# Layer-3 input projection: transposes of the split activations moved from TensorE to the sync DMA queue, projection done as split fp16 products, schedule tables retuned

A Trainium2 kernel in raw Bass, reviewed for correctness before it was run.

## The reference

~~~python
import numpy as np
import jax
import jax.numpy as jnp
def _softmax(x, axis=-1):
    return jax.nn.softmax(x, axis=axis)
def _gelu(x):
    return jax.nn.gelu(x, approximate=True)
def _silu(x):
    return jax.nn.silu(x)
def _sigmoid(x):
    return jax.nn.sigmoid(x)
def _layernorm(x, axis=-1, eps=1e-05):
    m = jnp.mean(x, axis=axis, keepdims=True)
    v = jnp.var(x, axis=axis, keepdims=True)
    return (x - m) / jnp.sqrt(v + eps)
def _scatter_add(tgt, idx, src, axis=0):
    return tgt.at[idx].add(src)
def _segment_sum(src, seg, n):
    return jax.ops.segment_sum(src, seg, n)
kernel_name = 'mk_adj_preln_d4_adj_r2_c31503'
def setup_inputs(seed: int=0):
    np.random.seed(seed)
    _w = jnp.asarray
    def _rec_inputs():
        import jax
        import jax.numpy as jnp
        _gk = jax.random.key(seed)
        x = -0.000929 + 1 * jax.random.normal(jax.random.fold_in(_gk, 1), (4096, 128), jnp.float32)
        _a = jax.random.bernoulli(jax.random.fold_in(_gk, 2), 0.00195312, (4096, 4096))
        _a = jnp.logical_or(_a, jnp.swapaxes(_a, -1, -2))
        _a = jnp.logical_or(_a, jnp.eye(4096, dtype=bool))
        _af = _a.astype(jnp.float32)
        adj = _af
        return (x, adj)
    x, adj = _rec_inputs()
    def _L0_gnn_setup():
        import jax, jax.numpy as jnp
        import numpy as np
        N, D = (4096, 128)
        EDGE_PROB = 0.005
        COS_EPS = 1e-08
        key = jax.random.key(seed)
        kx, ka = jax.random.split(key)
        x = jax.random.normal(kx, (N, D), dtype=jnp.float32)
        adj = (jax.random.uniform(ka, (N, N)) < EDGE_PROB).astype(jnp.float32)
        return {'t': jnp.float32(0.0), 'x': x, 'adj': adj, 'alpha': jnp.float32(0.5), 'beta': jnp.float32(1.0)}
    _L0_gnn_all = _L0_gnn_setup()
    _L0_gnn_in = {k: v for k, v in _L0_gnn_all.items() if k in ('t', 'alpha', 'beta')}
    del _L0_gnn_all
    def _L1_gnn_setup():
        import jax, jax.numpy as jnp
        import numpy as np
        N = 4096
        F_IN = 128
        F_OUT = 128
        key = jax.random.key(seed)
        k1, k2, k3, k4, k5 = jax.random.split(key, 5)
        x = jax.random.normal(k1, (N, F_IN), dtype=jnp.float32)
        adj = jax.random.uniform(k2, (N, N), dtype=jnp.float32)
        kernel = jax.random.normal(k3, (F_IN, F_OUT), dtype=jnp.float32) * 0.05
        bias = jax.random.normal(k4, (F_OUT,), dtype=jnp.float32) * 0.05
        beta = jax.random.uniform(k5, (N,), dtype=jnp.float32)
        return {'x': x, 'adj': adj, 'kernel': kernel, 'bias': bias, 'beta': beta}
    _L1_gnn_all = _L1_gnn_setup()
    _L1_gnn_in = {k: v for k, v in _L1_gnn_all.items() if k in ('kernel', 'bias', 'beta')}
    del _L1_gnn_all
    def _L2_gnn_setup():
        import jax, jax.numpy as jnp
        import numpy as np
        N = 8192
        C = 128
        F = 128
        key = jax.random.key(seed)
        k1, k2, k3, k4 = jax.random.split(key, 4)
        X = jax.random.normal(k1, (N, C), dtype=jnp.float32)
        adj = jax.random.uniform(k2, (N, N), dtype=jnp.float32)
        W = jax.random.normal(k3, (C, F), dtype=jnp.float32) * 0.05
        b = jax.random.normal(k4, (F,), dtype=jnp.float32) * 0.05
        return {'X': X, 'adj': adj, 'W': W, 'b': b}
    _L2_gnn_all = _L2_gnn_setup()
    _L2_gnn_in = {k: v for k, v in _L2_gnn_all.items() if k in ('W', 'b')}
    del _L2_gnn_all
    def _L3_gnn_setup():
        import jax, jax.numpy as jnp
        import numpy as np
        EPS = 1e-07
        MAX_TANH = 1.0 - 1e-06
        def _norm(v):
            return jnp.maximum(jnp.linalg.norm(v, axis=-1, keepdims=True), EPS)
        def log_map_zero(y):
            n = _norm(y)
            return jnp.arctanh(jnp.clip(n, 0.0, MAX_TANH)) * y / n
        def exp_map_zero(v):
            n = _norm(v)
            return jnp.tanh(n) * v / n
        def h_add(x, y):
            xy = jnp.sum(x * y, axis=-1, keepdims=True)
            x2 = jnp.sum(x * x, axis=-1, keepdims=True)
            y2 = jnp.sum(y * y, axis=-1, keepdims=True)
            num = (1.0 + 2.0 * xy + y2) * x + (1.0 - x2) * y
            den = 1.0 + 2.0 * xy + x2 * y2
            return num / jnp.maximum(den, EPS)
        def h_mul(x, W):
            return exp_map_zero(log_map_zero(x) @ W)
        key = jax.random.key(seed)
        k1, k2, k3, k4 = jax.random.split(key, 4)
        N, F_IN, F_OUT = (4096, 128, 128)
        x = 0.05 * jax.random.normal(k1, (N, F_IN), dtype=jnp.float32)
        a = (jax.random.uniform(k2, (N, N)) < 0.01).astype(jnp.float32)
        adj = a / jnp.maximum(a.sum(axis=1, keepdims=True), 1.0)
        lim_e = np.sqrt(6.0 / (F_IN + F_IN)) * np.sqrt(2.0)
        lim_l = np.sqrt(6.0 / (2 * F_IN + F_OUT)) * np.sqrt(2.0)
        embed = jax.random.uniform(k3, (F_IN, F_IN), minval=-lim_e, maxval=lim_e, dtype=jnp.float32)
        layer = jax.random.uniform(k4, (2 * F_IN, F_OUT), minval=-lim_l, maxval=lim_l, dtype=jnp.float32)
        embed_bias = jnp.zeros((F_IN,), dtype=jnp.float32)
        layer_bias = jnp.zeros((F_OUT,), dtype=jnp.float32)
        return {'x': x, 'adj': adj, 'embed': embed, 'layer': layer, 'embed_bias': embed_bias, 'layer_bias': layer_bias}
    _L3_gnn_all = _L3_gnn_setup()
    _L3_gnn_in = {k: v for k, v in _L3_gnn_all.items() if k in ('embed', 'layer', 'embed_bias', 'layer_bias')}
    del _L3_gnn_all
    return {'x': x, 'adj': adj, 'L0_gnn_t': _L0_gnn_in['t'], 'L0_gnn_alpha': _L0_gnn_in['alpha'], 'L0_gnn_beta': _L0_gnn_in['beta'], 'L1_gnn_kernel': _L1_gnn_in['kernel'], 'L1_gnn_bias': _L1_gnn_in['bias'], 'L1_gnn_beta': _L1_gnn_in['beta'], 'L2_gnn_W': _L2_gnn_in['W'], 'L2_gnn_b': _L2_gnn_in['b'], 'L3_gnn_embed': _L3_gnn_in['embed'], 'L3_gnn_layer': _L3_gnn_in['layer'], 'L3_gnn_embed_bias': _L3_gnn_in['embed_bias'], 'L3_gnn_layer_bias': _L3_gnn_in['layer_bias']}
def reference(x, adj, L0_gnn_t, L0_gnn_alpha, L0_gnn_beta, L1_gnn_kernel, L1_gnn_bias, L1_gnn_beta, L2_gnn_W, L2_gnn_b, L3_gnn_embed, L3_gnn_layer, L3_gnn_embed_bias, L3_gnn_layer_bias):
    import jax
    import jax.numpy as jnp
    def _L0_gnn_ref(t, x, adj, alpha, beta):
        import jax, jax.numpy as jnp
        import numpy as np
        N, D = (4096, 128)
        EDGE_PROB = 0.005
        COS_EPS = 1e-08
        deg = jnp.clip(adj.sum(axis=1), 1.0)
        dis = deg ** (-0.5)
        adj_norm = dis[:, None] * adj * dis[None, :]
        diffusion = adj_norm @ x - x
        norms = jnp.maximum(jnp.linalg.norm(x, axis=-1), COS_EPS)
        sim = x @ x.T / (norms[:, None] * norms[None, :])
        attn = jax.nn.softmax(beta * sim * adj, axis=1)
        attn = jax.lax.stop_gradient(attn)
        return diffusion + jax.nn.sigmoid(alpha) * (attn @ x - x)
    def _L1_gnn_ref(x, adj, kernel, bias, beta):
        import jax, jax.numpy as jnp
        import numpy as np
        N = 4096
        F_IN = 128
        F_OUT = 128
        inv_deg = 1.0 / (jnp.sum(adj, axis=1) + beta)
        agg = adj @ x + beta[:, None] * x
        out = inv_deg[:, None] * agg @ kernel + bias
        return out
    def _L2_gnn_ref(X, adj, W, b):
        import jax, jax.numpy as jnp
        import numpy as np
        N = 8192
        C = 128
        F = 128
        adj_hat = adj + jnp.eye(adj.shape[0], dtype=adj.dtype)
        d_inv_sqrt = 1.0 / jnp.sqrt(jnp.sum(adj_hat, axis=1))
        adj_norm = adj_hat * d_inv_sqrt[:, None] * d_inv_sqrt[None, :]
        out = adj_norm @ (X @ W) + b
        return jax.nn.relu(out)
    def _L3_gnn_ref(x, adj, embed, layer, embed_bias, layer_bias):
        import jax, jax.numpy as jnp
        import numpy as np
        EPS = 1e-07
        MAX_TANH = 1.0 - 1e-06
        def _norm(v):
            return jnp.maximum(jnp.linalg.norm(v, axis=-1, keepdims=True), EPS)
        def log_map_zero(y):
            n = _norm(y)
            return jnp.arctanh(jnp.clip(n, 0.0, MAX_TANH)) * y / n
        def exp_map_zero(v):
            n = _norm(v)
            return jnp.tanh(n) * v / n
        def h_add(x, y):
            xy = jnp.sum(x * y, axis=-1, keepdims=True)
            x2 = jnp.sum(x * x, axis=-1, keepdims=True)
            y2 = jnp.sum(y * y, axis=-1, keepdims=True)
            num = (1.0 + 2.0 * xy + y2) * x + (1.0 - x2) * y
            den = 1.0 + 2.0 * xy + x2 * y2
            return num / jnp.maximum(den, EPS)
        def h_mul(x, W):
            return exp_map_zero(log_map_zero(x) @ W)
        h = h_mul(x, embed)
        h = h_add(h, embed_bias[None, :])
        neigh = exp_map_zero(adj @ log_map_zero(h))
        out = h_mul(jnp.concatenate((x, neigh), axis=1), layer)
        out = h_add(out, layer_bias[None, :])
        return out
    h = jnp.maximum(_layernorm(x, axis=-1), 0.0)
    x = x + _L0_gnn_ref(L0_gnn_t, h, adj, L0_gnn_alpha, L0_gnn_beta)
    h = jnp.maximum(_layernorm(x, axis=-1), 0.0)
    x = x + _L1_gnn_ref(h, adj, L1_gnn_kernel, L1_gnn_bias, L1_gnn_beta)
    h = jnp.maximum(_layernorm(x, axis=-1), 0.0)
    x = x + _L2_gnn_ref(h, adj, L2_gnn_W, L2_gnn_b)
    h = jnp.maximum(_layernorm(x, axis=-1), 0.0)
    x = x + _L3_gnn_ref(h, adj, L3_gnn_embed, L3_gnn_layer, L3_gnn_embed_bias, L3_gnn_layer_bias)
    return x
_drawn_inputs = setup_inputs
def setup_inputs(seed=0):
    import zlib
    import numpy as np
    out = dict(_drawn_inputs(seed))
    spreads = {'L3_gnn_embed_bias': (0.0, 0.8), 'L3_gnn_layer_bias': (0.0, 0.8)}
    factors = {'L1_gnn_beta': 8.0, 'L3_gnn_embed': 3.164}
    for name, (base, spread) in spreads.items():
        noise = np.random.default_rng([zlib.crc32(name.encode()), seed]).standard_normal(out[name].shape)
        drawn = base * np.exp(spread * noise) if base else spread * noise
        out[name] = jnp.asarray(drawn.astype(out[name].dtype))
    for name, factor in factors.items():
        out[name] = (out[name] * factor).astype(out[name].dtype)
    return out
~~~

## The kernel before

This version passed the check below.

Parts that the change does not touch are left out, as marked.

~~~python
from contextlib import ExitStack
import concourse.bass as bass
from concourse import mybir
F32, F16 = mybir.dt.float32, mybir.dt.float16
U8, U16, F8 = mybir.dt.uint8, mybir.dt.uint16, mybir.dt.float8e4
ALU, ACT = mybir.AluOpType, mybir.ActivationFunctionType
N, D = 4096, 128
P = 128
NB = N // P
NP = NB // 2
BC = 4
NCH = NB // BC
CW = BC * P
HALF = N // 2
NG = 4
GB = NB // NG
RING = 4
PAIRS = NP * NCH
BANKS = 3
DUO_BANKS = 9
CAST_AHEAD = 10
EXTRA_CAST_AT = (40, 72)
SLOTS = 4
UNIT = N // 4
TPU = UNIT // 2 // P
UPC = 4 * BC
SUM_AT = [6, 8, 10, 12, 14]
HD_AT = [7, 9, 11, 13, 15]
LOW_AT = [9, 11, 13, 15]
FILL_AT = [27, 28, 29, 30]
TAIL_AT = [1, 2, 4, 5]
DEGREES_AT = {(4, 8): (0, 4), (6, 8): (4, 7), (7, 4): (7, 8)}
ROOT_AT = {(4, 9): 0, (4, 11): 1, (4, 13): 2, (5, 1): 3, (6, 9): 4, (6, 11): 5, (6, 13): 6,
           (7, 5): 7}
H_SCALE = 4096.0
U_SCALE = 16384.0
A_BYTE = 64.0
A_VALUE = 2.0
E_SHIFT = 10.0
LN_EPS, COS_EPS, EPS = 1e-5, 1e-8, 1e-7
MAX_TANH = 1.0 - 1e-6
QUARTERS = ([(0, q) for q in range(7)] + [(1, q) for q in range(7)] + [(0, 7), (1, 7)]
            + [(c, q) for c in range(2, NCH) for q in range(8)])
QUARTERS_0 = ([(c, q) for q4 in ((0, 1, 2, 3), (4, 5), (6, 7)) for c in (0, 1) for q in q4]
              + [(c, q) for c in range(2, NCH) for q in range(8)])
QUARTERS_3 = ([(c, q) for q4 in ((0, 1, 2, 3), (4, 5)) for c in (0, 1, 2) for q in q4]
              + [(3, q) for q in range(4)] + [(c, q) for c in (0, 1, 2) for q in (6, 7)]
              + [(3, q) for q in range(4, 8)]
              + [(c, q) for c in range(4, NCH) for q in range(8)])
W_0 = [15, 22, 29, 36, 43, 50, 57, 64]
W_1 = [15, 21, 27, 33, 40, 48, 56, 64]
W_AFTER = (W_0, W_1, [15, 20, 29, 35, 46, 51, 61, 67], [24, 26, 33, 35, 42, 49, 57, 64])
T_AFTER = ((), (), [20, 25, 37, 41, 53, 57, 69, 73], ())
V_AFTER = tuple([t + 1 for t in ts] for ts in T_AFTER)
def program(nc, x_in, adj, alpha, beta, l1_kernel, l1_bias, l1_beta, l2_w, l2_b, embed, layer,
            embed_bias, layer_bias, out):
    ctx = ExitStack()
    with ctx:
        def sb(name, shape, dt=F32):
            return ctx.enter_context(nc.sbuf_tensor(name, shape, dt))
        def sem(name):
            return ctx.enter_context(nc.semaphore(name))
        ds = bass.ds
# ... lines 64 to 67 left out
        LO, HI = 0, 1
# ... lines 69 to 79 left out
        e_parts = sb("e_parts", [P, 2, RING, CW], F16)
        agg_sb = ez[:, 0, :]
        hf = ez[:, 1, :].rearrange("p (b f) -> p b f", f=D)
        g_f = ez[:, 2:4, :].rearrange("p a (b f) -> p (a b) f", f=D)
        ep = e_parts[:, :, :, :].rearrange("p a r n -> p (a r n)")
        hs = ep[:, 0:2 * CW].rearrange("p (b r f) -> p b r f", r=2, f=D)
        v0 = ep[:, 2 * CW:6 * CW].bitcast(F32).rearrange("p (b f) -> p b f", f=D)
        act_junk = ep[:, 6 * CW:8 * CW].bitcast(F32).rearrange("p (b f) -> p b f", f=D)
        tmp = bytes8[:, 0, :].bitcast(F32).rearrange("p (b f) -> p b f", f=D)
        ht_sb = bytes8[:, 1, :].bitcast(F32)
        h0f = adj_t[:, :, (NCH - 1) * CW:].bitcast(F32).rearrange("p c (t f) -> p c t f", t=2)
        u0f = adj_t[:, :, 5 * CW:6 * CW].bitcast(F32).rearrange("p c (t f) -> p c t f", t=2)
        att_sb = sb("att_sb", [P, BC, D + 1])
        kernel_sb = sb("kernel_sb", [D, D])
        w_sb = sb("w_sb", [D, D])
        embed_top = sb("embed_top", [D, 2, D])
        layer_bot_sb = sb("layer_bot_sb", [D, D])
        layer_bot = layer_bot_sb[:, :]
        ident32_sb = sb("ident32_sb", [P, P])
# ... lines 99 to 112 left out
        mv0 = sb("mv0", [P, NB, 2])
        small = sb("small", [P, 4, BC])
        rec, ve, rs, nb = (small[:, n, :] for n in range(4))
        PB = 2 * BC
        hyp = att_sb[:, :, :].rearrange("p b f -> p (b f)")[:, 0:26 * PB].rearrange(
            "p (n b) -> p n b", b=PB)
        (n_h, l_h, v_sq, n_v, v_y, a_c, b_c, at_n, at_o, at_t, at_u, at_l, at_w, th_q, th,
         th_a, th_x, x2, a_sq, n_a, n_h2, cat_sq, n_cat, tq, h2_sq, r_a) = (
            hyp[:, n, :] for n in range(26))
        ps_s = ctx.enter_context(nc.psum_tensor("ps_s", [P, 4, CW], F32))
        ps_acc = ctx.enter_context(nc.psum_tensor("ps_acc", [P, 2, CW], F32))
        ps_t = ctx.enter_context(nc.psum_tensor("ps_t", [P, 2, CW], F32))
        score_banks = (ps_s[:, 0:2, :], ps_s[:, 2:4, :], ps_t[:, :, :])
        def bank_of(p):
            return p % 2 if p < DUO_BANKS else p % BANKS
        stage4 = stage[:, :, :].rearrange("p a (b n) -> p (a b) n", b=2)
        bytes4 = bytes8[:, :, :].rearrange("p a (b n) -> p (a b) n", b=2)
        def unit_of(n):
            return n // UPC * BC + n % BC, n % UPC // BC
        att_acc = ps_acc[:, :, :].rearrange("p k (b f) -> p (k b) f", b=2)
        w_out = ps_s[:, 0, :].rearrange("p (b f) -> p b f", f=D)
        w_out2 = ps_s[:, :, :].rearrange("p (a r) (b f) -> p a r b f", r=2, f=D)
        prep_out2 = ps_s[:, 2:4, :].rearrange("p a (b r f) -> p (a b) r f", b=2, r=2)
        names = ("params_in stored cast_done ident_ok sig_e col_ok stats_ok "
                 "rstd_ok scale_ok relu_ok hi_ok sq_ok norm_ok split0_ok u_ok ut_ps "
                 "ut_hi_ok ut_ok s_done z_done exp_done ehi_done elo_done e_used acc_free "
                 "pow_in pow_ok hd_sum hd_hi hd_ok agg_done agg_out agg_turned w_done l_stats "
                 "l_rstd l_scale l_relu l_split ht_ps ht_out prep_done bias_in hw_out x_done "
                 "h_sq_in n_h_ok v_sq_in n_v_ok h2_sq_in n_h2_ok a_sq_in n_a_ok cat_sq_in "
                 "n_cat_ok tanh_in tanh_out ln_in ln_out h2_ok v_ok v_out split_g diag_hi diag_ok "
                 "x_less x_att").split()
        adj_in = [sem(f"adj_in{n}") for n in range(SLOTS)]
        adj_turned = [sem(f"adj_turned{n}") for n in range(SLOTS)]
        x_loaded = [sem(f"x_loaded{n}") for n in range(NG)]
        (params_in, stored, cast_done, ident_ok, sig_e, col_ok, stats_ok,
         rstd_ok, scale_ok, relu_ok, hi_ok, sq_ok, norm_ok, split0_ok, u_ok, ut_ps,
         ut_hi_ok, ut_ok, s_done, z_done, exp_done, ehi_done, elo_done, e_used, acc_free,
         pow_in, pow_ok, hd_sum, hd_hi, hd_ok, agg_done, agg_out, agg_turned, w_done, l_stats,
         l_rstd, l_scale, l_relu, l_split, ht_ps, ht_out, prep_done, bias_in, hw_out, x_done,
         h_sq_in, n_h_ok, v_sq_in, n_v_ok, h2_sq_in, n_h2_ok, a_sq_in, n_a_ok, cat_sq_in,
         n_cat_ok, tanh_in, tanh_out, ln_in, ln_out, h2_ok, v_ok, v_out, split_g, diag_hi,
         diag_ok, x_less, x_att) = (
            sem(n) for n in names)
        adj_rows = adj.rearrange("(c p t) n -> p c t n", p=P, t=2)
        x_view = x_in.rearrange("(c p t) f -> p c t f", p=P, t=2)
        out_view = out.rearrange("(c p t) f -> p c t f", p=P, t=2)
        N_PARAMS = 12
        def parts_of(buf):
            return h_c if buf else h_a[:, :, :, 0:D]
        PAIR = slice(0, PB)
# ... lines 163 to 170 left out
        def _(sp):
# ... lines 172 to 185 left out
                                       bytes4[:, n % SLOTS, :].bitcast(U16)
                                       ).then_inc(adj_turned[n % SLOTS], 16)
            for n in range(SLOTS):
                load_unit(n)
            for n in range(UPC * NCH):
                sp.wait_ge(cast_done, n + 1)
                if n + SLOTS < UPC * NCH:
                    load_unit(n + SLOTS)
                turn_unit(n)
            with sp.Fori(0, NCH) as m:
                sp.wait_ge(x_done, m + 1)
                sp.dma_start(out_view[:, ds(2 * m, 2), :, :], pairs(x[:, ds(BC * m, BC), :])
                             ).then_inc(stored, 16)
            sp.wait_ge(stored, 16 * NCH)
        @block.gpsimd
        def _(pool):
            g = nc.gpsimd
            g.memset(ident16[:, :], 0.0).then_inc(ident_ok, 1)
            g.memset(ident16x2[:, :], 0.0).then_inc(ident_ok, 1)
            g.memset(ident32, 0.0).then_inc(ident_ok, 1)
# ... lines 206 to 210 left out
            g.memset(half, 0.5).then_inc(ident_ok, 1)
            g.memset(h_a[:, :, LO, D:D + 2], 0.0).then_inc(ident_ok, 1)
            g.memset(h_a[:, :, HI, D:D + 2], 1.0).then_inc(ident_ok, 1)
            pool.wait_ge(ident_ok, 10)
            def power(col, e):
# ... lines 216 to 222 left out
            def high_h(q):
                pool.wait_ge(relu_ok, q + 1)
                dst = h_a[:, BC * q:BC * (q + 1), :, 0:D].rearrange(
                    "p (c t) r f -> p c t r f", t=2)
                g.tensor_copy(dst[:, :, :, HI, :], h0f[:, 2 * q:2 * q + 2]).then_inc(hi_ok, 1)
            def low_h(q):
                pool.wait_ge(hi_ok, q + 1)
                dst = h_a[:, BC * q:BC * (q + 1), :, 0:D].rearrange(
                    "p (c t) r f -> p c t r f", t=2)
                g.tensor_tensor(dst[:, :, :, LO, :], h0f[:, 2 * q:2 * q + 2], dst[:, :, :, HI, :],
                                ALU.subtract).then_inc(split0_ok, 1)
            def high_pair(p):
                pool.wait_ge(exp_done, p + 1)
                if p >= 2:
                    pool.wait_ge(e_used, 2 * p - 2)
                for at in (2 * p % RING, 2 * p % RING + 1):
                    g.tensor_copy(e_parts[:, HI, at, :], ez[:, at, :]).then_inc(ehi_done, 1)
            def root_degree(c):
                pool.wait_ge(pow_in, 1 if c < 4 else 2 if c < 7 else 3)
                power(dis[:, BC * c:BC * (c + 1)], neg_half).then_inc(pow_ok, 1)
            rstd0(0)
# ... lines 244 to 276 left out
            power(d2, neg_half).then_inc(pow_ok, 1)
            def rstd(at):
                pool.wait_ge(l_stats, at + 1)
                power(ve, neg_half).then_inc(l_rstd, 1)
            def root(src, dst, ready, done, count):
                pool.wait_ge(ready, count)
# ... lines 283 to 285 left out
            with pool.Fori(0, NCH) as m:
                rstd(m)
                pool.wait_ge(l_relu, m + 1)
                g.tensor_tensor(x[:, ds(BC * m, BC), :], x[:, ds(BC * m, BC), :],
                                l1_bias_bc.unsqueeze(1).broadcast_to([P, BC, D]), ALU.add
                                ).then_inc(bias_in, 1)
            with pool.Fori(0, NCH) as m:
                rstd(NCH + m)
            def root_h(m, par):
                root(sq_h[:, ds(BC * m, BC)], of_chunk(n_h, par), h_sq_in, n_h_ok, m + 1)
            def root_v(at, par):
                root(of_chunk(v_sq, par), of_chunk(n_v, par), v_sq_in, n_v_ok, at + 1)
            def roots_of_pair(i):
# ... lines 299 to 325 left out
        def _(act):
            a = nc.scalar
            one = lambda v: v.rearrange("(a n) -> a n", a=1).broadcast_to([P, v.shape[0]])
            for dst, src in ((alpha_c, one(alpha)), (beta_c, one(beta)),
# ... lines 330 to 333 left out
                             (eb_bc, one(embed_bias)), (lb_bc, one(layer_bias))):
                act.dma_start(dst, src).then_inc(params_in, 16)
            act.dma_start(l1b.rearrange("p (c t) -> p c t", t=2),
                          l1_beta.rearrange("(c p t) -> p c t", p=P, t=2)).then_inc(params_in, 16)
            def cast_unit(n):
                rows, cq = unit_of(n)
                act.wait_ge(adj_in[n % SLOTS], (n // SLOTS + 1) * 16)
                if n >= SLOTS:
                    act.wait_ge(adj_turned[n % SLOTS], n // SLOTS * 16)
                a.activation(bytes4[:, n % SLOTS, :], stage4[:, n % SLOTS, :], ACT.Copy,
                             scale=A_BYTE, accum_out=deg_parts[:, rows, cq:cq + 1]
                             ).then_inc(cast_done, 1)
            def relu_quarter(q):
                if q % 2 == 0:
                    act.wait_ge(scale_ok, q + 2)
                for k in range(BC * q, BC * (q + 1)):
                    last = a.activation(h0f[:, k // 2, k % 2, :], x[:, k, :], ACT.Relu,
                                        bias=nb0[:, k:k + 1], scale=rs0[:, k:k + 1])
                last.then_inc(relu_ok, 1)
            def put_ut(q):
                act.wait_ge(ut_ps, q + 1)
                a.activation(u_t[:, HI, CW * q:CW * (q + 1)], ps_t[:, q % 2, :], ACT.Copy
                             ).then_inc(ut_hi_ok, 1)
            def exp_pair(p):
                act.wait_ge(z_done, p + 1)
                if p >= 2:
                    act.wait_ge(elo_done, 2 * (p - 1))
                at = 2 * p % RING
                a.activation(ez[:, at:at + 2, :], score_banks[bank_of(p)], ACT.Exp, scale=beta_s,
                             bias=shift_c).then_inc(exp_done, 1)
            def high_hd(m):
                act.wait_ge(pow_ok, NCH)
                act.wait_ge(hd_sum, m + 1)
                hd = hd_of(m)
                for b in range(BC):
# ... lines 369 to 385 left out
            relu_quarter(5)
            act.wait_ge(params_in, 16 * N_PARAMS)
            a.activation(e_alpha, alpha_c, ACT.Exp, scale=-1.0).then_inc(sig_e, 1)
            cast_unit(5)
            put_ut(2)
# ... lines 391 to 393 left out
            cast_unit(7)
            act.wait_ge(col_ok, 2)
            exp_pair(0)
            relu_quarter(7)
# ... lines 398 to 421 left out
            for p in range(9, PAIRS):
                exp_pair(p)
                for _ in range(2 if p in EXTRA_CAST_AT else 1):
                    if unit == UPC * (NCH - 1):
                        act.wait_ge(x_less, NCH)
                    if unit < UPC * NCH:
                        cast_unit(unit)
# ... lines 429 to 431 left out
            for m in range(len(HD_AT), NCH):
                high_hd(m)
            def agg_evac(at, bank):
                act.wait_ge(agg_done, at + 1)
                act.wait_ge(w_done, at + 1)
                a.activation(agg_sb, bank, ACT.Copy,
                             scale=1.0 / (H_SCALE * A_VALUE)).then_inc(agg_out, 1)
            def relu_chunk(m, at):
                act.wait_ge(l_scale, at + 1)
                act.wait_ge(l_split, at + 1)
                for b in range(BC):
                    last = a.activation(hf[:, b, :], x[:, ds(BC * m + b, 1), :]
                                        .rearrange("p a f -> p (a f)"), ACT.Relu,
                                        bias=nb[:, b:b + 1], scale=rs[:, b:b + 1])
                last.then_inc(l_relu, 1)
            def ht_evac(at):
                act.wait_ge(ht_ps, at + 1)
                a.activation(ht_sb, ps_t[:, 0, :], ACT.Copy, scale=1.0 / H_SCALE
                             ).then_inc(ht_out, 1)
            def diag_high(m):
                for b in range(BC):
                    k = ds(BC * m + b, 1)
                    last = a.activation(diag[:, HI, k, :].rearrange("p a f -> p (a f)"), ident32,
                                        ACT.Copy, scale=beta2[:, k])
                last.then_inc(diag_hi, 1)
            def layer0_chunk(m, bank):
                agg_evac(m, bank)
                relu_chunk(m, m)
                diag_high(m)
            act.wait_ge(s_done, PAIRS)
            act.wait_ge(pow_in, 4)
            for m in (0, 1):
                layer0_chunk(m, ps_t[:, m, :])
# ... lines 465 to 467 left out
            with act.Fori(0, NCH // 2) as i:
                for par in range(2):
                    agg_evac(NCH + 2 * i + par, ps_acc[:, par, :])
                    relu_chunk(2 * i + par, NCH + 2 * i + par)
            def squares(src, dst, scale=1.0, ready=None, count=0):
                act.drain()
                if ready is not None:
                    act.wait_ge(ready, count)
                for b in range(BC):
                    last = a.activation(act_junk[:, b, :], src(b), ACT.Square, scale=scale,
                                        accum_out=dst(b))
                return last
            def squares_h(m):
                squares(lambda b: hf[:, b, :], lambda b: sq_h[:, ds(BC * m + b, 1)],
                        scale=1.0 / H_SCALE).then_inc(h_sq_in, 1)
            def prep_evac(m, par):
                act.wait_ge(prep_done, m + 1)
                a.activation(v0[:, BC * par:BC * (par + 1), :], prep_out2[:, :, 0, :], ACT.Copy
                             ).then_inc(v_out, 1)
                squares(lambda b: prep_out2[:, b, 0, :],
                        lambda b: v_sq[:, BC * par + b:BC * par + b + 1]).then_inc(v_sq_in, 1)
                a.activation(hw[:, ds(BC * m, BC), :], prep_out2[:, :, 1, :], ACT.Copy
                             ).then_inc(hw_out, 1)
            def ln_step(k, cut=PAIR):
                act.wait_ge(ln_in, k)
                a.activation(at_l[:, cut], at_u[:, cut], ACT.Ln).then_inc(ln_out, 1)
            def tanh_step(k, src, cut=PAIR):
                act.wait_ge(tanh_in, k)
                a.activation(th[:, cut], src, ACT.Tanh).then_inc(tanh_out, 1)
            def squares_h2(i):
                for par in range(2):
                    squares(lambda b: g_f[:, BC * par + b, :],
                            lambda b: h2_sq[:, BC * par + b:BC * par + b + 1],
                            ready=h2_ok, count=2 * i + par + 1
                            ).then_inc(h2_sq_in, 1)
            agg_evac(2 * NCH, ps_acc[:, 0, :])
            relu_chunk(0, 2 * NCH)
            squares_h(0)
            agg_evac(2 * NCH + 1, ps_acc[:, 1, :])
            ht_evac(0)
            relu_chunk(1, 2 * NCH + 1)
            squares_h(1)
            prep_evac(0, 0)
            with act.Fori(0, NCH // 2 - 1) as i:
                m = 2 * i + 2
                ht_evac(m - 1)
                ln_step(2 * i + 1)
                prep_evac(m - 1, 1)
                tanh_step(i + 1, n_v)
                agg_evac(2 * NCH + m, ps_acc[:, 0, :])
                squares_h2(i)
                ln_step(2 * i + 2)
                agg_evac(2 * NCH + m + 1, ps_acc[:, 1, :])
                relu_chunk(m, 2 * NCH + m)
                squares_h(m)
                ht_evac(m)
                relu_chunk(m + 1, 2 * NCH + m + 1)
                squares_h(m + 1)
                prep_evac(m, 0)
            i = NCH // 2 - 1
            ht_evac(NCH - 1)
            ln_step(2 * i + 1)
            prep_evac(NCH - 1, 1)
            tanh_step(i + 1, n_v)
            squares_h2(i)
            ln_step(2 * i + 2)
            def layer3_part(i, pars, k):
                banks = (ps_acc[:, 0, :], ps_acc[:, 1, :], ps_t[:, 1, :], ps_t[:, 0, :])
                for par in pars:
                    agg_evac(3 * NCH + 2 * i + par, banks[(2 * i + par) % 4])
# ... lines 538 to 543 left out
                for par in pars:
                    squares(lambda b: v0[:, BC * par + b, :],
                            lambda b: v_sq[:, BC * par + b:BC * par + b + 1],
                            ready=v_ok, count=2 * i + par + 1
                            ).then_inc(v_sq_in, 1)
                ln_step(NCH + k + 1, cut)
                tanh_step(NCH // 2 + 2 * k + 2, n_v[:, cut], cut)
# ... lines 551 to 555 left out
        def _(dve):
            v = nc.vector
            def stats0(n):
# ... lines 559 to 565 left out
                v.tensor_scalar(rs0[:, GB * n:GB * (n + 1)], mv0[:, GB * n:GB * (n + 1), 1],
                                LN_EPS, None, ALU.add).then_inc(stats_ok, 1)
            def scale0(n):
                g = slice(GB * n, GB * (n + 1))
# ... lines 570 to 582 left out
            def norm0_in(n):
                g = slice(GB * n, GB * (n + 1))
                dve.drain()
                v.tensor_scalar(norm0[:, g], sq_h[:, g], COS_EPS * COS_EPS,
                                (H_SCALE / U_SCALE) ** 2, ALU.max, ALU.mult).then_inc(sq_ok, 1)
            norm_pairs = norm0.rearrange("p (c t) -> p c t", t=2)
            def scale_u(q):
# ... lines 590 to 593 left out
            def low_ut(q):
                dve.wait_ge(ut_hi_ok, q + 1)
                cols_q = slice(CW * q, CW * (q + 1))
                v.tensor_tensor(u_t[:, LO, cols_q], ps_t[:, q % 2, :], u_t[:, HI, cols_q],
                                ALU.subtract).then_inc(ut_ok, 1)
            def x_minus_h(c, blocks):
                v.scalar_tensor_tensor(pairs(x[:, blocks, :]), h0f[:, c, :, :], x_coef,
                                       pairs(x[:, blocks, :]), ALU.mult, ALU.add
                                       ).then_inc(x_less, 1)
            def beta_columns():
# ... lines 604 to 607 left out
                dve.drain()
                v.tensor_scalar(shift_c, shift_c, E_SHIFT, None, ALU.add).then_inc(col_ok, 1)
            def gate_columns():
                dve.wait_ge(sig_e, 1)
# ... lines 612 to 618 left out
            def z_pair(p):
                c, k = p // NP, p % NP
                if k % BC == 0:
                    for at in adj_turned:
                        dve.wait_ge(at, 16 * (BC * c + k // BC + 1))
                dve.wait_ge(s_done, p + 1)
                pair = score_banks[bank_of(p)]
# ... lines 626 to 640 left out
            def att_tail(c, b):
# ... lines 642 to 645 left out
                v.scalar_tensor_tensor(xb, att_sb[:, b, 0:D], rec[:, b:b + 1], xb,
                                       ALU.mult, ALU.add).then_inc(x_att, 1)
            def degrees(first, end):
                cut = slice(BC * first, BC * end)
                dve.wait_ge(cast_done, UPC * end)
# ... lines 651 to 655 left out
            def sum_hd(m):
                if m == 0:
                    for at in adj_turned:
                        dve.wait_ge(at, 16 * UPC // SLOTS * NCH)
                elif m >= 2:
                    dve.wait_ge(hd_ok, m - 1)
# ... lines 662 to 748 left out
                att_tail(NCH - 1, b)
            dve.drain()
            for m in range(len(SUM_AT), NCH):
                low_hd(m)
                if m + 2 < NCH:
                    sum_hd(m + 2)
            dve.drain()
            for n, (y, y2) in enumerate(((eb_bc, y2_embed), (lb_bc, y2_layer))):
                v.scalar_tensor_tensor(g_f[:, n, :], y, 1.0, y, ALU.mult, ALU.mult, accum_out=y2)
            v.tensor_scalar(beta2, l1b, A_VALUE, None, ALU.mult)
            dve.drain()
            v.tensor_scalar(d2, deg, 1.0 / A_BYTE, 1.0, ALU.mult, ALU.add).then_inc(pow_in, 1)
            v.scalar_tensor_tensor(inv_deg, deg, 1.0 / A_BYTE, l1b, ALU.mult, ALU.add)
            dve.drain()
            v.reciprocal(inv_deg, inv_deg)
            dve.drain()
            def update_x(col, src, m):
                for b in range(BC):
                    xb = x[:, ds(BC * m + b, 1), :].rearrange("p a f -> p (a f)")
                    v.scalar_tensor_tensor(xb, src[:, b, :], col[:, ds(BC * m + b, 1)], xb,
                                           ALU.mult, ALU.add)
                dve.drain()
            def norm_stats(m):
# ... lines 772 to 777 left out
                dve.drain()
                v.tensor_scalar(ve, mv[:, :, 1], LN_EPS, None, ALU.add).then_inc(l_stats, 1)
            def norm_scale(L, m):
                dve.wait_ge(l_rstd, NCH * L + m + 1)
                if L == 1:
                    v.scalar_tensor_tensor(rs, ve, H_SCALE, d2[:, ds(BC * m, BC)],
                                           ALU.mult, ALU.mult)
                else:
                    v.tensor_scalar(rs, ve, H_SCALE, None, ALU.mult)
                dve.drain()
                v.scalar_tensor_tensor(nb, mv[:, :, 0], -1.0, rs, ALU.mult, ALU.mult
                                       ).then_inc(l_scale, 1)
            def split(dst, src, done):
                v.tensor_copy(dst[:, :, HI, :], src)
                dve.drain()
                v.tensor_tensor(dst[:, :, LO, :], src, dst[:, :, HI, :], ALU.subtract
                                ).then_inc(done, 1)
            def split_h(L, m):
                dve.wait_ge(l_relu, NCH * L + m + 1)
                split(hs if L == 2 else parts_of(L % 2)[:, ds(BC * m, BC), :, :], hf, l_split)
            dve.wait_ge(pow_ok, NCH + 1)
            with dve.Fori(0, NCH) as m:
                dve.wait_ge(w_done, m + 2)
                update_x(dis, w_out, m)
                norm_stats(m)
                norm_scale(0, m)
                split_h(0, m)
                dve.wait_ge(diag_hi, m + 1)
                for b in range(BC):
# ... lines 807 to 812 left out
            with dve.Fori(0, NCH) as m:
                dve.wait_ge(w_done, NCH + m + 2)
                dve.wait_ge(bias_in, m + 1)
                update_x(inv_deg, w_out, m)
                norm_stats(m)
                norm_scale(1, m)
                split_h(1, m)
            def atanh_begin(n, factor, cut=PAIR):
# ... lines 821 to 829 left out
                dve.drain()
                v.tensor_scalar(at_u[:, cut], at_t[:, cut], 1.0, None, ALU.add).then_inc(ln_in, 1)
                dve.drain()
                v.scalar_tensor_tensor(at_w[:, cut], at_u[:, cut], -1.0, n[:, cut], ALU.add,
# ... lines 834 to 844 left out
            def dot_with(y, ready, count, pars=(0, 1)):
                for par in pars:
# ... lines 847 to 850 left out
                    dve.drain()
            def exp_map_add(scale, y2, at, k_tanh, pars=(0, 1)):
                cut = part_cut(pars)
                dve.wait_ge(n_v_ok, at + pars[-1] + 1)
                v.tensor_tensor(n_v[:, cut], n_v[:, cut], scale[:, cut], ALU.mult)
                dve.drain()
                v.tensor_scalar(n_v[:, cut], n_v[:, cut], EPS, None, ALU.max).then_inc(tanh_in, 1)
                dve.drain()
                v.reciprocal(th_q[:, cut], n_v[:, cut])
# ... lines 860 to 915 left out
            def log_end(i, par):
                cut = slice(BC * par, BC * (par + 1))
                v.tensor_tensor(g_f[:, cut, :], g_f[:, cut, :], l_h[:, cut].unsqueeze(2)
                                .broadcast_to([P, BC, D]), ALU.mult)
                dve.drain()
                split(parts_of(0)[:, ds(BC * (2 * i + par), BC), :, :], g_f[:, cut, :], split_g)
            for m in range(2):
                layer2_x(m)
                norm_scale(2, m)
                split_h(2, m)
            with dve.Fori(0, NCH // 2 - 1) as i:
                m = 2 * i + 2
                embed_begin(i)
                layer2_x(m)
                log_begin(i)
                norm_scale(2, m)
                atanh_end(l_h, 2 * i + 2)
                split_h(2, m)
                layer2_x(m + 1)
# ... lines 935 to 943 left out
            def layer3_part(i, pars, k):
# ... lines 945 to 980 left out
                for par in pars:
# ... lines 982 to 985 left out
                    for b in range(BC * par, BC * (par + 1)):
                        xb = x[:, ds(PB * i + b, 1), :].rearrange("p a f -> p (a f)")
                        last = v.scalar_tensor_tensor(xb, v0[:, b, :], a_c[:, b:b + 1], xb,
                                                      ALU.mult, ALU.add)
                    last.then_inc(x_done, 1)
            with dve.Fori(0, NCH // 2 - 2) as i:
                layer3_part(i, (0, 1), i)
# ... lines 993 to 995 left out
        def _(pe):
            t = nc.tensor
            pe.wait_ge(ident_ok, 10)
            def turn_u(q):
                pe.wait_ge(u_ok, q + 1)
                if q >= 2:
                    pe.wait_ge(ut_ok, q - 1)
                for k in range(BC * q, BC * (q + 1)):
                    last = t.transpose(ps_t[:, q % 2, P * (k % BC):P * (k % BC + 1)],
                                       u0f[:, k // 2, k % 2, :], ident32)
                last.then_inc(ut_ps, 1)
            def scores(p):
                c = p // NP
                before = [o for o in range(max(0, p - BANKS), p) if bank_of(o) == bank_of(p)]
                if before:
                    pe.wait_ge(exp_done, before[-1] + 1)
                if p < NP:
                    pe.wait_ge(ut_ok, NCH if bank_of(p) == 2 else 2 * (p % NP) // BC + 1)
                for k in (2 * (p % NP), 2 * (p % NP) + 1):
                    for n, (rj, ri) in enumerate(((HI, HI), (HI, LO), (LO, HI))):
# ... lines 1016 to 1020 left out
            def att_products(g_s):
                c, s = g_s // NB, g_s % NB
                if c == 0 and s % BC == 0:
                    pe.wait_ge(split0_ok, s // BC + 1)
                if c and s == 0:
                    pe.wait_ge(acc_free, 2 * c)
                pe.wait_ge(elo_done, g_s + 1)
                for b in range(BC):
                    for n, (re, rh) in enumerate(((HI, HI), (HI, LO), (LO, HI))):
# ... lines 1030 to 1067 left out
            def aggregate(L, c, q):
                h = parts_of((L + 1) % 2)
                if L == 0 and c < 2:
                    acc = ps_t[:, c, :]
                elif L == 3 and c % 4 >= 2:
                    acc = ps_t[:, 3 - c % 4, :]
                else:
                    acc = ps_acc[:, c % 2, :]
                if q == 0:
                    if L == 3 and c >= 2:
                        if c >= 4:
                            pe.wait_ge(agg_out, NCH * L + c - 3)
                        elif c == 3:
                            pe.wait_ge(ht_out, NCH)
                    elif L == 0 and c < 2:
                        pe.wait_ge(exp_done, PAIRS - 2)
                        for at in adj_turned:
                            pe.wait_ge(at, 16 * UPC // SLOTS * NCH)
                    elif L == 0 and c < 4:
                        pe.wait_ge(acc_free, 2 * NCH)
                    else:
                        pe.wait_ge(agg_out, NCH * L + c - 1)
                if c < (4 if L == 3 else 2):
                    ready, n = ((hd_ok, 0), (l_split, 1), (l_split, NCH + 1), (split_g, 0))[L]
                    pe.wait_ge(ready, n + q + 1)
                if L == 1 and q == NB // BC - 1:
                    pe.wait_ge(diag_ok, c + 1)
                    for b in range(BC):
                        for rh, rd in ((HI, HI), (HI, LO), (LO, HI)):
# ... lines 1097 to 1113 left out
            for p in range(NP * (NCH - 1), PAIRS):
                if p + BANKS < PAIRS:
                    scores(p + BANKS)
                for g_s in (2 * p, 2 * p + 1):
                    att_products(g_s)
                    if g_s % NB in FILL_AT:
                        aggregate(0, *QUARTERS_0[FILL_AT.index(g_s % NB)])
            pe.wait_ge(params_in, 16 * N_PARAMS)
            def weights(L, m):
                at = NCH * L + m
                pe.wait_ge(agg_out, at + 1)
                if L < 3:
                    if at:
                        pe.wait_ge(l_stats, at)
                    for b in range(BC):
                        block_t = agg_sb[:, P * b:P * (b + 1)]
# ... lines 1130 to 1134 left out
                else:
                    if m == 0:
                        pe.wait_ge(l_stats, 3 * NCH)
                    elif m == 1:
                        pe.wait_ge(hw_out, NCH)
                    else:
                        pe.wait_ge(v_ok, m - 1)
                    for b in range(BC):
                        last = t.transpose(w_out2[:, m % 2, 1, b, :],
                                           agg_sb[:, P * b:P * (b + 1)], ident32)
                    last.then_inc(agg_turned, 1)
                    for b in range(BC):
                        last = t.matmul(w_out2[:, m % 2, 0, b, :], agg_sb[:, P * b:P * (b + 1)],
                                        layer_bot, start=True, stop=True)
                last.then_inc(w_done, 1)
            def turn_h(L, m):
                pe.wait_ge(l_split, NCH * L + m + 2)
                for b in range(BC):
                    for r in (LO, HI):
                        last = t.matmul(ps_t[:, 0, P * b:P * (b + 1)], hs[:, b, r, :], ident16[:, :],
                                        start=(r == LO), stop=(r == HI))
                last.then_inc(ht_ps, 1)
            def prepare(L, m):
                pe.wait_ge(ht_out, m + 1)
                for b in range(BC):
                    last = t.matmul(prep_out2[:, b, :, :], ht_sb[:, P * b:P * (b + 1)],
                                    embed_top[:, :, :], start=True, stop=True)
                last.then_inc(prep_done, 1)
            def small_steps(L, idx):
                for steps, after in ((weights, W_AFTER), (turn_h, T_AFTER), (prepare, V_AFTER)):
                    for m, at in enumerate(after[L]):
                        if at == idx:
                            steps(L, m)
            for L in range(4):
                quarters = (QUARTERS_0, QUARTERS, QUARTERS, QUARTERS_3)[L]
                for idx, (c, q) in enumerate(quarters):
                    if L or idx >= len(FILL_AT):
                        aggregate(L, c, q)
                    if L:
# ... lines 1174 to 1176 left out
_INS = ["x", "adj", "L0_gnn_alpha", "L0_gnn_beta", "L1_gnn_kernel", "L1_gnn_bias", "L1_gnn_beta",
        "L2_gnn_W", "L2_gnn_b", "L3_gnn_embed", "L3_gnn_layer", "L3_gnn_embed_bias",
        "L3_gnn_layer_bias"]
def kernel(**inputs):
# ... lines 1181 to 1185 left out
    for n in _INS:
# ... lines 1187 to 1189 left out
        args.append(nc.dram_tensor(f"in_{n}", v.shape, mybir.dt.from_np(v.dtype),
                                   kind="ExternalInput").ap())
    out = nc.dram_tensor("out_0", (N, D), F32, kind="ExternalOutput").ap()
# ... lines 1193 to 1196 left out
~~~

## The change

The change takes the transposes of the last layer's normalised input off TensorE and ScalarE by giving them to the sync queue's crossbar transpose, which the adjacency load already uses. The transposed high and low fp16 halves then feed three fp16 products against a scaled high/low split of the embed and layer-top weights, in place of a float32 matmul. The scale of the weights and activations is taken out when ScalarE evacuates PSUM. Because `ps_t` is no longer needed for transposes, chunk 3 of the last aggregation can start without waiting, and the step tables are adjusted to match.

~~~diff
--- before.py
+++ after.py
@@ -33,8 +33,9 @@
 ROOT_AT = {(4, 9): 0, (4, 11): 1, (4, 13): 2, (5, 1): 3, (6, 9): 4, (6, 11): 5, (6, 13): 6,
            (7, 5): 7}
 H_SCALE = 4096.0
 U_SCALE = 16384.0
+W_SCALE = 64.0
 A_BYTE = 64.0
 A_VALUE = 2.0
 E_SHIFT = 10.0
 LN_EPS, COS_EPS, EPS = 1e-5, 1e-8, 1e-7
@@ -43,16 +44,14 @@
             + [(c, q) for c in range(2, NCH) for q in range(8)])
 QUARTERS_0 = ([(c, q) for q4 in ((0, 1, 2, 3), (4, 5), (6, 7)) for c in (0, 1) for q in q4]
               + [(c, q) for c in range(2, NCH) for q in range(8)])
 QUARTERS_3 = ([(c, q) for q4 in ((0, 1, 2, 3), (4, 5)) for c in (0, 1, 2) for q in q4]
-              + [(3, q) for q in range(4)] + [(c, q) for c in (0, 1, 2) for q in (6, 7)]
-              + [(3, q) for q in range(4, 8)]
+              + [(3, q) for q in range(6)] + [(c, q) for c in (0, 1, 2, 3) for q in (6, 7)]
               + [(c, q) for c in range(4, NCH) for q in range(8)])
 W_0 = [15, 22, 29, 36, 43, 50, 57, 64]
 W_1 = [15, 21, 27, 33, 40, 48, 56, 64]
-W_AFTER = (W_0, W_1, [15, 20, 29, 35, 46, 51, 61, 67], [24, 26, 33, 35, 42, 49, 57, 64])
-T_AFTER = ((), (), [20, 25, 37, 41, 53, 57, 69, 73], ())
-V_AFTER = tuple([t + 1 for t in ts] for ts in T_AFTER)
+W_AFTER = (W_0, W_1, [15, 20, 29, 35, 46, 51, 61, 67], [26, 28, 36, 38, 44, 50, 57, 64])
+V_AFTER = ((), (), [23, 27, 39, 43, 55, 59, 71, 75], ())
 def program(nc, x_in, adj, alpha, beta, l1_kernel, l1_bias, l1_beta, l2_w, l2_b, embed, layer,
             embed_bias, layer_bias, out):
     ctx = ExitStack()
     with ctx:
@@ -85,9 +84,9 @@
         hs = ep[:, 0:2 * CW].rearrange("p (b r f) -> p b r f", r=2, f=D)
         v0 = ep[:, 2 * CW:6 * CW].bitcast(F32).rearrange("p (b f) -> p b f", f=D)
         act_junk = ep[:, 6 * CW:8 * CW].bitcast(F32).rearrange("p (b f) -> p b f", f=D)
         tmp = bytes8[:, 0, :].bitcast(F32).rearrange("p (b f) -> p b f", f=D)
-        ht_sb = bytes8[:, 1, :].bitcast(F32)
+        ht = bytes8[:, 1, :].bitcast(F16).rearrange("p (b r i) -> p b r i", b=BC, r=2)
         h0f = adj_t[:, :, (NCH - 1) * CW:].bitcast(F32).rearrange("p c (t f) -> p c t f", t=2)
         u0f = adj_t[:, :, 5 * CW:6 * CW].bitcast(F32).rearrange("p c (t f) -> p c t f", t=2)
         att_sb = sb("att_sb", [P, BC, D + 1])
         kernel_sb = sb("kernel_sb", [D, D])
@@ -118,8 +117,10 @@
             "p (n b) -> p n b", b=PB)
         (n_h, l_h, v_sq, n_v, v_y, a_c, b_c, at_n, at_o, at_t, at_u, at_l, at_w, th_q, th,
          th_a, th_x, x2, a_sq, n_a, n_h2, cat_sq, n_cat, tq, h2_sq, r_a) = (
             hyp[:, n, :] for n in range(26))
+        embed16 = att_sb[:, :, :].rearrange("p b f -> p (b f)")[:, 26 * PB:26 * PB + 2 * D].bitcast(
+            F16).rearrange("p (r a f) -> p r a f", r=2, a=2)
         ps_s = ctx.enter_context(nc.psum_tensor("ps_s", [P, 4, CW], F32))
         ps_acc = ctx.enter_context(nc.psum_tensor("ps_acc", [P, 2, CW], F32))
         ps_t = ctx.enter_context(nc.psum_tensor("ps_t", [P, 2, CW], F32))
         score_banks = (ps_s[:, 0:2, :], ps_s[:, 2:4, :], ps_t[:, :, :])
@@ -136,9 +137,9 @@
         names = ("params_in stored cast_done ident_ok sig_e col_ok stats_ok "
                  "rstd_ok scale_ok relu_ok hi_ok sq_ok norm_ok split0_ok u_ok ut_ps "
                  "ut_hi_ok ut_ok s_done z_done exp_done ehi_done elo_done e_used acc_free "
                  "pow_in pow_ok hd_sum hd_hi hd_ok agg_done agg_out agg_turned w_done l_stats "
-                 "l_rstd l_scale l_relu l_split ht_ps ht_out prep_done bias_in hw_out x_done "
+                 "l_rstd l_scale l_relu l_split ht_in embed_ok prep_done bias_in hw_out x_done "
                  "h_sq_in n_h_ok v_sq_in n_v_ok h2_sq_in n_h2_ok a_sq_in n_a_ok cat_sq_in "
                  "n_cat_ok tanh_in tanh_out ln_in ln_out h2_ok v_ok v_out split_g diag_hi diag_ok "
                  "x_less x_att").split()
         adj_in = [sem(f"adj_in{n}") for n in range(SLOTS)]
@@ -147,9 +148,9 @@
         (params_in, stored, cast_done, ident_ok, sig_e, col_ok, stats_ok,
          rstd_ok, scale_ok, relu_ok, hi_ok, sq_ok, norm_ok, split0_ok, u_ok, ut_ps,
          ut_hi_ok, ut_ok, s_done, z_done, exp_done, ehi_done, elo_done, e_used, acc_free,
          pow_in, pow_ok, hd_sum, hd_hi, hd_ok, agg_done, agg_out, agg_turned, w_done, l_stats,
-         l_rstd, l_scale, l_relu, l_split, ht_ps, ht_out, prep_done, bias_in, hw_out, x_done,
+         l_rstd, l_scale, l_relu, l_split, ht_in, embed_ok, prep_done, bias_in, hw_out, x_done,
          h_sq_in, n_h_ok, v_sq_in, n_v_ok, h2_sq_in, n_h2_ok, a_sq_in, n_a_ok, cat_sq_in,
          n_cat_ok, tanh_in, tanh_out, ln_in, ln_out, h2_ok, v_ok, v_out, split_g, diag_hi,
          diag_ok, x_less, x_att) = (
             sem(n) for n in names)
@@ -191,8 +192,18 @@
                 sp.wait_ge(cast_done, n + 1)
                 if n + SLOTS < UPC * NCH:
                     load_unit(n + SLOTS)
                 turn_unit(n)
+            for m in range(NCH):
+                sp.wait_ge(l_split, NCH * 2 + m + 2)
+                if m:
+                    sp.wait_ge(prep_done, m)
+                for n in range(2):
+                    sp.dma_start_transpose(
+                        ht[:, 2 * n:2 * n + 2, :, :].rearrange("p b r i -> p (b r) i")
+                        .bitcast(U16),
+                        hs[:, 2 * n:2 * n + 2, :, :].rearrange("p b r f -> p (b r f)")
+                        .bitcast(U16)).then_inc(ht_in, 16)
             with sp.Fori(0, NCH) as m:
                 sp.wait_ge(x_done, m + 1)
                 sp.dma_start(out_view[:, ds(2 * m, 2), :, :], pairs(x[:, ds(BC * m, BC), :])
                              ).then_inc(stored, 16)
@@ -443,12 +454,8 @@
                     last = a.activation(hf[:, b, :], x[:, ds(BC * m + b, 1), :]
                                         .rearrange("p a f -> p (a f)"), ACT.Relu,
                                         bias=nb[:, b:b + 1], scale=rs[:, b:b + 1])
                 last.then_inc(l_relu, 1)
-            def ht_evac(at):
-                act.wait_ge(ht_ps, at + 1)
-                a.activation(ht_sb, ps_t[:, 0, :], ACT.Copy, scale=1.0 / H_SCALE
-                             ).then_inc(ht_out, 1)
             def diag_high(m):
                 for b in range(BC):
                     k = ds(BC * m + b, 1)
                     last = a.activation(diag[:, HI, k, :].rearrange("p a f -> p (a f)"), ident32,
@@ -481,14 +488,16 @@
                 squares(lambda b: hf[:, b, :], lambda b: sq_h[:, ds(BC * m + b, 1)],
                         scale=1.0 / H_SCALE).then_inc(h_sq_in, 1)
             def prep_evac(m, par):
                 act.wait_ge(prep_done, m + 1)
-                a.activation(v0[:, BC * par:BC * (par + 1), :], prep_out2[:, :, 0, :], ACT.Copy
-                             ).then_inc(v_out, 1)
+                back = 1.0 / (H_SCALE * W_SCALE)
+                a.activation(v0[:, BC * par:BC * (par + 1), :], prep_out2[:, :, 0, :], ACT.Copy,
+                             scale=back).then_inc(v_out, 1)
                 squares(lambda b: prep_out2[:, b, 0, :],
-                        lambda b: v_sq[:, BC * par + b:BC * par + b + 1]).then_inc(v_sq_in, 1)
-                a.activation(hw[:, ds(BC * m, BC), :], prep_out2[:, :, 1, :], ACT.Copy
-                             ).then_inc(hw_out, 1)
+                        lambda b: v_sq[:, BC * par + b:BC * par + b + 1],
+                        scale=back).then_inc(v_sq_in, 1)
+                a.activation(hw[:, ds(BC * m, BC), :], prep_out2[:, :, 1, :], ACT.Copy,
+                             scale=back).then_inc(hw_out, 1)
             def ln_step(k, cut=PAIR):
                 act.wait_ge(ln_in, k)
                 a.activation(at_l[:, cut], at_u[:, cut], ACT.Ln).then_inc(ln_out, 1)
             def tanh_step(k, src, cut=PAIR):
@@ -503,15 +512,13 @@
             agg_evac(2 * NCH, ps_acc[:, 0, :])
             relu_chunk(0, 2 * NCH)
             squares_h(0)
             agg_evac(2 * NCH + 1, ps_acc[:, 1, :])
-            ht_evac(0)
             relu_chunk(1, 2 * NCH + 1)
             squares_h(1)
             prep_evac(0, 0)
             with act.Fori(0, NCH // 2 - 1) as i:
                 m = 2 * i + 2
-                ht_evac(m - 1)
                 ln_step(2 * i + 1)
                 prep_evac(m - 1, 1)
                 tanh_step(i + 1, n_v)
                 agg_evac(2 * NCH + m, ps_acc[:, 0, :])
@@ -519,14 +526,12 @@
                 ln_step(2 * i + 2)
                 agg_evac(2 * NCH + m + 1, ps_acc[:, 1, :])
                 relu_chunk(m, 2 * NCH + m)
                 squares_h(m)
-                ht_evac(m)
                 relu_chunk(m + 1, 2 * NCH + m + 1)
                 squares_h(m + 1)
                 prep_evac(m, 0)
             i = NCH // 2 - 1
-            ht_evac(NCH - 1)
             ln_step(2 * i + 1)
             prep_evac(NCH - 1, 1)
             tanh_step(i + 1, n_v)
             squares_h2(i)
@@ -754,10 +759,14 @@
                     sum_hd(m + 2)
             dve.drain()
             for n, (y, y2) in enumerate(((eb_bc, y2_embed), (lb_bc, y2_layer))):
                 v.scalar_tensor_tensor(g_f[:, n, :], y, 1.0, y, ALU.mult, ALU.mult, accum_out=y2)
+            v.tensor_scalar(embed16[:, HI, :, :], embed_top[:, :, :], W_SCALE, None, ALU.mult)
             v.tensor_scalar(beta2, l1b, A_VALUE, None, ALU.mult)
             dve.drain()
+            v.scalar_tensor_tensor(embed16[:, LO, :, :], embed_top[:, :, :], W_SCALE,
+                                   embed16[:, HI, :, :], ALU.mult, ALU.subtract
+                                   ).then_inc(embed_ok, 1)
             v.tensor_scalar(d2, deg, 1.0 / A_BYTE, 1.0, ALU.mult, ALU.add).then_inc(pow_in, 1)
             v.scalar_tensor_tensor(inv_deg, deg, 1.0 / A_BYTE, l1b, ALU.mult, ALU.add)
             dve.drain()
             v.reciprocal(inv_deg, inv_deg)
@@ -791,10 +800,12 @@
                 v.tensor_copy(dst[:, :, HI, :], src)
                 dve.drain()
                 v.tensor_tensor(dst[:, :, LO, :], src, dst[:, :, HI, :], ALU.subtract
                                 ).then_inc(done, 1)
-            def split_h(L, m):
+            def split_h(L, m, first=False):
                 dve.wait_ge(l_relu, NCH * L + m + 1)
+                if L == 2 and not first:
+                    dve.wait_ge(ht_in, 32 * m)
                 split(hs if L == 2 else parts_of(L % 2)[:, ds(BC * m, BC), :, :], hf, l_split)
             dve.wait_ge(pow_ok, NCH + 1)
             with dve.Fori(0, NCH) as m:
                 dve.wait_ge(w_done, m + 2)
@@ -921,9 +932,9 @@
                 split(parts_of(0)[:, ds(BC * (2 * i + par), BC), :, :], g_f[:, cut, :], split_g)
             for m in range(2):
                 layer2_x(m)
                 norm_scale(2, m)
-                split_h(2, m)
+                split_h(2, m, m == 0)
             with dve.Fori(0, NCH // 2 - 1) as i:
                 m = 2 * i + 2
                 embed_begin(i)
                 layer2_x(m)
@@ -1076,10 +1087,8 @@
                 if q == 0:
                     if L == 3 and c >= 2:
                         if c >= 4:
                             pe.wait_ge(agg_out, NCH * L + c - 3)
-                        elif c == 3:
-                            pe.wait_ge(ht_out, NCH)
                     elif L == 0 and c < 2:
                         pe.wait_ge(exp_done, PAIRS - 2)
                         for at in adj_turned:
                             pe.wait_ge(at, 16 * UPC // SLOTS * NCH)
@@ -1146,23 +1155,21 @@
                     for b in range(BC):
                         last = t.matmul(w_out2[:, m % 2, 0, b, :], agg_sb[:, P * b:P * (b + 1)],
                                         layer_bot, start=True, stop=True)
                 last.then_inc(w_done, 1)
-            def turn_h(L, m):
-                pe.wait_ge(l_split, NCH * L + m + 2)
+            def prepare(L, m):
+                pe.wait_ge(ht_in, 32 * (m + 1))
+                if m == 0:
+                    pe.wait_ge(embed_ok, 1)
+                else:
+                    pe.wait_ge(hw_out, m)
                 for b in range(BC):
-                    for r in (LO, HI):
-                        last = t.matmul(ps_t[:, 0, P * b:P * (b + 1)], hs[:, b, r, :], ident16[:, :],
-                                        start=(r == LO), stop=(r == HI))
-                last.then_inc(ht_ps, 1)
-            def prepare(L, m):
-                pe.wait_ge(ht_out, m + 1)
-                for b in range(BC):
-                    last = t.matmul(prep_out2[:, b, :, :], ht_sb[:, P * b:P * (b + 1)],
-                                    embed_top[:, :, :], start=True, stop=True)
+                    for n, (rh, rw) in enumerate(((HI, HI), (HI, LO), (LO, HI))):
+                        last = t.matmul(prep_out2[:, b, :, :], ht[:, b, rh, :],
+                                        embed16[:, rw, :, :], start=(n == 0), stop=(n == 2))
                 last.then_inc(prep_done, 1)
             def small_steps(L, idx):
-                for steps, after in ((weights, W_AFTER), (turn_h, T_AFTER), (prepare, V_AFTER)):
+                for steps, after in ((weights, W_AFTER), (prepare, V_AFTER)):
                     for m, at in enumerate(after[L]):
                         if at == idx:
                             steps(L, m)
             for L in range(4):
~~~

## The check

The check is the build for the chip, then a run in the instruction-level simulator with its race detector on. The run must end, and the outputs must be finite and agree with the reference within bounds. The ways it can end:

A. it passes
B. a data race: two accesses to the same memory (SBUF, PSUM or DRAM) that nothing orders, a PSUM bank conflict among them
C. a semaphore race: a wait that different increments can meet, or an increment or clear that is not ordered with a wait and can change what the wait sees
D. deadlock or hang: instructions wait on each other for ever, whether the build finds the cycle, the simulator stops, or the run times out
E. NaN or inf turns up in an output or on the way
F. wrong values: finite, but they differ from the reference by more than the check allows
G. a read of memory that was never written or still holds another tile's data, or an access out of bounds
H. the build refuses the kernel: no space, an operand or instruction that the hardware rules do not allow, or a check of the builder such as low-precision accumulation
I. the chip stops the program with an error

## The review, before the run

The riskiest parts are the single-buffered `hs` and `ht`, now crossed by DMA, and the waits that vanished with `ht_ps` and `ht_out`.

**`hs`.** DVE writes it in `split_h(2, m)` and two SP DMAs read it.
- RAW: `l_split` carries one initial increment, since layer 1 already waits for `q + 2`. `sp.wait_ge(l_split, NCH * 2 + m + 2)` is therefore exactly the end of split m. The drain inside `split` covers the HI half.
- WAR: `dve.wait_ge(ht_in, 32 * m)` is two DMAs of 16 for each earlier m. Only m = 0 skips it.

**`ht`.** The DMAs write it and PE reads it.
- RAW: `pe.wait_ge(ht_in, 32 * (m + 1))`.
- WAR: `sp.wait_ge(prep_done, m)`, which means `prepare(m-1)` has finished.
- The bytes were adjacency slots 2 and 3. DVE waited for every `adj_turned` in `sum_hd(0)`, so `l_split` passes that order to SP.

**Shared count on `ht_in`.** The Trainium skill's DMA page warns that DMAs in flight on one semaphore can satisfy each other's waits. Here the DMAs of m start only after `prepare(m-1)`, which needed the full 32·m. Only one pair is in flight, and each wait asks for its whole total. The same page's two-stream transpose hazard does not apply, because every transpose is issued from SP.

**`prep_out2` (`ps_s` banks 2 and 3).**
- Reuse is guarded by `pe.wait_ge(hw_out, m)`. The `hw` copy is the last ScalarE read of `prep_evac(m-1)`.
- Each bank holds two 256-column blocks. The three-product group of one block ends before the next block's `start`, so the cleared written-bits harm nothing.

**`ps_t[:, 0, :]`.** With `turn_h` gone, its last reader before layer 3 is the layer-0 chunk-0 evacuation. PE passed that `agg_out` long before. Dropping the `ht_out` wait for c == 3 is sound.

**Deadlock.**
- Layer-2 order on PE remains w0 w1 p0 p1 w2 w3 p2 p3 …, with p6 and p7 falling at layer-3 indices 7 and 11.
- `split_h(2, m)` needs DMA m−1, which needs `prepare(m-2)`. For m = 4 that is p2 at 39, before w4 at 46. For m = 7 it is p5 at 59, before w7 at 67.
- p1 needs `hw_out` 1. ScalarE reaches it after `relu_chunk(1)`, which needs only w1 and split 0.
- `QUARTERS_3` still has 64 distinct entries. Chunks 0 to 3 end at 25, 27, 29 and 31, in evacuation order. Quarters 4 and 5 first appear at 12, after w7 at 3. Quarters 6 and 7 first appear at 24, after p7 at 11.
- Weights at 26, 28, 36, 38, 44, 50, 57 and 64 each follow their chunk. c = 7 at 56 needs `agg_out` 28, which needs w2 at 36.

**`embed16`.**
- It takes float columns 208 to 463 of the 516 in `att_sb`. `hyp` ends at 26·8 = 208, so they do not overlap.
- It is written after the last `att_tail` and a drain. HI and LO are separated by a drain, and `embed_ok` covers both.
- `embed_top` has landed by then: DVE waits for `sig_e`, which ScalarE raises after all 12 parameter DMAs.

**Layout.** Source [128, 512] u16 and destination [128, 4, 128] agree with `turn_unit`'s 512-column source and `TPU` = 4 tiles. Tile (b r) becomes `ht[f, b, r, i]`, which is the lhsT needed. `HI`/`LO` index the same axis in `hs`, `ht` and `embed16`.

**Numerics.** h·4096 is at most about 11.3·4096 = 46,300, below fp16's maximum. Weights reach about 0.685·64 = 44. The omitted LO·LO term is around 2⁻²² relative. `back` = 2⁻¹⁸ is applied to `v0`, to `hw`, and inside `Square` before squaring, so all three uses are consistent.

**Semaphores.** Two names leave and two enter, in the same position in the string and in the tuple.

Least trust goes to the transpose's operand form: a contiguous 3-D destination in `bytes8`, and its alignment, because the allocations and `turn_unit`'s destination are not shown. An unseen alias of the tail of `att_sb` comes second.

Chances: A 0.86, B 0.04, C 0.01, D 0.03, E 0.01, F 0.02, G 0.01, H 0.02, I 0.00.

Forecast: A

## The result

The version passed the check. It also gave the right result on a Trainium2 chip.

## Why

The change removes two semaphores, `ht_ps` and `ht_out`. In the old code `ht_evac`, which waited on the first and raised the second, gave three orders at once. The change holds because each of those orders has a replacement or is no longer needed.

**`hs`, written by DVE and read by the two transposes of each chunk.** Before, ScalarE ran `ht_evac(m-1)` ahead of `relu_chunk(m)`, so split m could not overwrite `hs` before it had been read. With `ht_evac` gone, ScalarE no longer gives that order for odd m; for even m from 2 on it still follows from `prep_evac(m-1)`, which stands ahead of `relu_chunk(m)` and waits for `prepare(m-1)`. The new line `dve.wait_ge(ht_in, 32 * m)` gives it: two DMAs of 16 for each of the m earlier chunks. Chunk 0 skips it through `first`, and no earlier transpose of `hs` exists then. A smaller count such as 16 * m could, for odd m, have left DMAs still reading while DVE wrote (not run). In the other direction, `sp.wait_ge(l_split, NCH * 2 + m + 2)` is the count the old `turn_h` used.

**`prep_out2`, one buffer in banks 2 and 3 of `ps_s`.** In the old code `ht_evac(m)` stood after `prep_evac(m-1)` on ScalarE, so `ht_out` also told PE that the banks had been read. In the new code `ht_in` reaches ScalarE only through split m and `relu_chunk(m)`, which for odd m stands ahead of `prep_evac(m-1)`; the `prep_done` that SP waits for is raised by PE itself. The added `pe.wait_ge(hw_out, m)` restores the order, since the `hw` copy is the last reader in `prep_evac`. Without it, an odd chunk m's products could be written while ScalarE was still evacuating chunk m−1 (not run).

**`ht`, single-buffered.** `sp.wait_ge(prep_done, m)` keeps chunk m's DMAs behind the matmuls of chunk m−1. It also means the DMAs of one chunk are the only ones raising `ht_in`. With that, and with PE and DVE waiting for full multiples of 32, partial completions of a later chunk cannot fill in for an earlier one.

**`ps_t[:, 0, :]`.** The dropped branch for c == 3 guarded against `ht_evac` still reading this bank. With `turn_h` gone, the layer-2 transposes no longer use the bank. Its earlier reader, the layer-0 evacuation of chunk 0, was passed by PE at `pe.wait_ge(agg_out, at + 1)` in `weights(0, 0)`.

**Progress.** The new cycle risk is split m → DMA m−1 → `prepare(m-2)`. On PE, `prepare(m-2)` stands ahead of `weights(2, m)` in every case: p0 at 23 before w2 at 29, p1 at 27 before w3 at 35, p2 at 39 before w4 at 46, up to p5 at 59 before w7 at 67. The last, p7 at 75, falls at layer-3 step 11, ahead of quarters 6 and 7, which start at 24. Had a `prepare` slid behind the aggregation steps that need its `split_g`, PE would have waited on itself.

**Numbers.** Activations carry 4096 and weights 64. `back` is applied to `v0`, to `hw` and inside `Square`, before the squaring, so the norm and the vector agree. Leaving `scale=back` off the squares would have made `v_sq` too large by 2^36 (not run). The bound on a scaled activation, about 46,000, is inside fp16.

The passing runs do not say how large the numerical margin is or whether every wait is strictly necessary. Whether the change is faster is not shown. The operand rules for the transpose are settled only in that the build accepted this form and both runs gave the right result with it.

## On a chip

A simulator pass leaves open the real completion order of the pieces of the two transposes that share `ht_in`; by the Trainium skill's page "DMA: Bandwidth & Descriptors", only the full count says that all data has landed, and the code waits for full multiples of 32. The chip run shown gave the right result, which agrees with that, but nothing shown says how many runs or timings it covers.

## The review in hindsight

The forecast was right. What decided it was checking the single buffers with counts, `hs` and `ht` in both directions and `prep_out2` for reuse: "two DMAs of 16 for each earlier m" for `hs`, "`prepare(m-1)` has finished" for `ht`, and "The `hw` copy is the last ScalarE read" for `prep_out2`. The deadlock step was also done with real positions, for example "p2 at 39, before w4 at 46", which closes the new dependency of a split on an earlier `prepare`.

One thing was left implicit. The review checked the new waits as they stand, but did not say what the removed `ht_evac` had ordered besides its own copy: the reuse of `hs` and of `prep_out2`, both through ScalarE's program order. Naming that would have shown why the two added waits are needed.

The least trust went to the transpose's operand form, which rests on lines not printed; the build and both runs accepted it.

## What to carry to other kernels

When a step moves from one engine to another, list every order that its old semaphore and its place in program order gave, including those for buffers that the step itself does not touch. Match each with a new wait, or show that it is no longer needed. Where several DMAs raise one semaphore, wait only for full totals and make sure later DMAs cannot start before that total is reached. When a schedule table changes, follow the new dependency through the positions for each trip.
